# A change to a kernel

A Trainium2 kernel in raw Bass. Each change is traced through the code before it is run; then its result is given, and at the end why.

## The inputs

From the reference program:

~~~python
kernel_name = 'mk_gnn_preln_d1_gnn_r8_ac0864'
_drawn_inputs = setup_inputs
def setup_inputs(seed: int=0):
    np.random.seed(seed)
    _w = jnp.asarray
    def _rec_inputs():
        import jax
        import jax.numpy as jnp
        _gk = jax.random.key(seed)
        x = -0.0005121 + 1.001 * jax.random.normal(jax.random.fold_in(_gk, 1), (12500, 64), jnp.float32)
        src = jax.random.randint(jax.random.fold_in(_gk, 2), (200000,), 0, 12500, jnp.int32)
        dst = jnp.minimum((12500 * jax.random.uniform(jax.random.fold_in(_gk, 3), (200000,)) ** 2.0).astype(jnp.int32), 99999)
        _o = jnp.argsort(dst, stable=True)
        src = src[_o]
        dst = dst[_o]
        return (x, src, dst)
    x, src, dst = _rec_inputs()
    def _L0_gnn_setup():
        import jax, jax.numpy as jnp
        import numpy as np
        N_NODES = 6250
        N_EDGES = 100000
        D_FEAT = 64
        D_HID = 128
        key = jax.random.key(seed)
        k_hid, k_w1, k_w2, k_src, k_dst = jax.random.split(key, 5)
        hid = jax.random.normal(k_hid, (N_NODES, D_FEAT), dtype=jnp.float32)
        W1 = jax.random.normal(k_w1, (2 * D_FEAT, D_HID), dtype=jnp.float32) * (1.0 / np.sqrt(2 * D_FEAT))
        b1 = jnp.zeros((D_HID,), dtype=jnp.float32)
        W2 = jax.random.normal(k_w2, (D_HID, D_FEAT), dtype=jnp.float32) * (1.0 / np.sqrt(D_HID))
        b2 = jnp.zeros((D_FEAT,), dtype=jnp.float32)
        src_idx = jax.random.randint(k_src, (N_EDGES,), 0, N_NODES, dtype=jnp.int64 if jax.config.jax_enable_x64 else jnp.int32)
        dst_idx = jax.random.randint(k_dst, (N_EDGES,), 0, N_NODES, dtype=jnp.int64 if jax.config.jax_enable_x64 else jnp.int32)
        return {'hid': hid, 'W1': W1, 'b1': b1, 'W2': W2, 'b2': b2, 'src_idx': src_idx, 'dst_idx': dst_idx}
    _L0_gnn_all = _L0_gnn_setup()
    _L0_gnn_in = {k: v for k, v in _L0_gnn_all.items() if k in ('W1', 'b1', 'W2', 'b2')}
    del _L0_gnn_all
    return {'x': x, 'src': src, 'dst': dst, 'L0_gnn_W1': _L0_gnn_in['W1'], 'L0_gnn_b1': _L0_gnn_in['b1'], 'L0_gnn_W2': _L0_gnn_in['W2'], 'L0_gnn_b2': _L0_gnn_in['b2']}
def setup_inputs(seed=0):
    import zlib
    import numpy as np
    out = dict(_drawn_inputs(seed))
    spreads = {'L0_gnn_b1': (0.0, 0.1), 'L0_gnn_b2': (0.0, 0.1)}
    factors = {}
    for name, (base, spread) in spreads.items():
        noise = np.random.default_rng([zlib.crc32(name.encode()), seed]).standard_normal(out[name].shape)
        drawn = base * np.exp(spread * noise) if base else spread * noise
        out[name] = jnp.asarray(drawn.astype(out[name].dtype))
    for name, factor in factors.items():
        out[name] = (out[name] * factor).astype(out[name].dtype)
    return out
~~~

## The kernel

This version passes the check below. Parts that the changes do not touch are left out, as marked.

~~~python
from contextlib import ExitStack
import concourse.bass as bass
from concourse import mybir
F32 = mybir.dt.float32
BF16 = mybir.dt.bfloat16
I32 = mybir.dt.int32
ALU = mybir.AluOpType
ACT = mybir.ActivationFunctionType
AX = mybir.AxisListType
NODES, FEAT, HID, EDGES = 12500, 64, 128, 200000
EPS = 1e-5
NP = 125
# ... lines 13 to 15 left out
SPLIT = 112
XT = 20
# ... lines 18 to 41 stand in the diff
    q_table = nc.dram_tensor("q_table", [NODES + WIN, HID], F32).ap()
    ctx = ExitStack()
    with ctx:
        def sb(name, shape, dt=F32):
            return ctx.enter_context(nc.sbuf_tensor(name, shape, dt))
        def sem(name):
            return ctx.enter_context(nc.semaphore(name))
        def sems(names):
            return [sem(n) for n in names.split()]
# ... lines 51 to 61 stand in the diff
        def of_area(rows, at, k, cols, **dims):
            return area[0:rows, at + k * cols:at + (k + 1) * cols].rearrange("p (a b) -> p a b", **dims)
# ... lines 64 to 70 left out
        acc = sb("acc", [128, ACOLS])
        NE = QT * QE
        src_i, dst_i, src_f, dst_f = (acc[:, k * NE:(k + 1) * NE] for k in range(4))
        src_i, dst_i = (a.bitcast(I32).rearrange("p (t e) -> p t e", t=QT) for a in (src_i, dst_i))
        src_f, dst_f = (a.rearrange("p (t e) -> p t e", t=QT) for a in (src_f, dst_f))
        low = sb("low", [128, QT])
        high = sb("high", [128, QT])
        span = sb("span", [128, QT])
        spans_i = sb("spans_i", [1, QT * 128], I32)
        widest = sb("widest", [1, 1], I32)
# ... lines 81 to 116 stand in the diff
        consts, pads, w1_zero, zeroed, w_in, b1_in, w2_in, b2_in, src_in, dst_in, q_pad = sems(
            "consts pads w1_zero zeroed w_in b1_in w2_in b2_in src_in dst_in q_pad")
        dst_cast, src_cast, low_done, base_psum, base_done, windows, dst_psum, src_psum, dst_table, src_table = sems(
            "dst_cast src_cast low_done base_psum base_done windows dst_psum src_psum dst_table src_table")
        x_in = [sem(f"x_in{n}") for n in range(LOADS)]
        total_done, mean_done, centred_done, sq_done, ss_done, std_done, rstd_done, h_done = sems(
            "total_done mean_done centred_done sq_done ss_done std_done rstd_done h_done")
        ht_psum, ht_done, p_psum, q_psum, p_staged, q_staged = sems("ht_psum ht_done p_psum q_psum p_staged q_staged")
        p_out, q_out = ([sem(f"{table}_out{k}") for k in range(STAGES)] for table in "pq")
# ... lines 126 to 159 stand in the diff
            with eng.If(most_nodes < WIN):
                fast()
            with eng.Else():
                general()
# ... lines 164 to 169 left out
        def items(eng, per_quad, per_window, after=None):
            count_items = eng.alloc_register("items")
            eng.reg_mov(count_items, 1)
            eng.wait_ge(windows_counted, 1)
            with eng.Fori(0, QUADS) as n:
                if per_quad:
                    per_quad(n)
                quad_windows = eng.value_load(windows_of[0:1, bass.ds(n, 1)], min_val=0, max_val=MOST)
                with eng.Fori(0, quad_windows) as j:
                    per_window(n, j, eng.snap(count_items))
                    eng.reg_add(count_items, count_items, 1)
                if after:
                    after(n)
# ... lines 183 to 190 stand in the diff
                at = (QT - 1) * 128 * QE
                rows = FULL - (QT - 1) * 128
                sp.dma_start(to[:, 0:QT - 1, :],
# ... lines 194 to 199 stand in the diff
                s = slice(n * XT, (n + 1) * XT)
                sp.dma_start(xs[0:SPLIT, s, :], x_v[0:SPLIT, s, :]).then_inc(x_in[n], 16)
                sp.dma_start(xs[SPLIT:NP, s, :], x_v[SPLIT:NP, s, :]).then_inc(x_in[n], 16)
# ... lines 203 to 209 left out
            for table, staged, stored, first in ((p_v, p_staged, p_out, 0), (q_v, q_staged, q_out, GROUPS)):
                for n in range(GROUPS):
# ... lines 212 to 214 left out
                    sp.dma_start(table[0:SPLIT, s, :], stage[k][0:SPLIT]).then_inc(stored[k], 16)
                    sp.dma_start(table[SPLIT:NP, s, :], stage[k][SPLIT:NP]).then_inc(stored[k], 16)
            for k in range(STAGES):
                sp.wait_ge(q_out[k], q_all_out[k])
# ... lines 219 to 231 stand in the diff
                    at = window_start(sp, low_n, j)
                    sp.wait_ge(item_done, m)
                    sp.dma_start(qw[:, 0, :], q_table[bass.ds(at, WIN), :]).then_inc(w_loaded, 16)
# ... lines 235 to 244 left out
            sp.wait_ge(out_done, 32 * (len(STORES) - 1))
        @block.gpsimd
        def _(pool):
# ... lines 248 to 255 stand in the diff
            nc.gpsimd.affine_select(out=ident[:, :], in_=ident[:, :], compare_op=ALU.not_equal, fill=1.0,
                                    base=0, pattern=[[-1, 128]], channel_multiplier=1).then_inc(consts, 1)
# ... lines 258 to 263 stand in the diff
            nc.gpsimd.iota(shift[:, :], pattern=[[WIN, MOST]], base=0, channel_multiplier=0,
                           allow_small_or_imprecise_dtypes=True).then_inc(consts, 1)
# ... lines 266 to 277 left out
                c = centred[n % CENTRED]
                nc.gpsimd.tensor_tensor(squares[:, n % 2], c, c, ALU.mult).then_inc(sq_done, 1)
# ... lines 280 to 310 stand in the diff
                nc.gpsimd.tensor_tensor(xs[:, s, :], xs[:, s, :], scaled[:, m], ALU.add).then_inc(added_done, 1)
        @block.scalar
# ... lines 313 to 325 stand in the diff
                                     scale=1.0 / FEAT).then_inc(std_done, 1)
            def ht_of(n):
# ... lines 328 to 344 left out
            for n in range(GROUPS + 2):
                if 1 <= n < GROUPS:
                    root_of(n)
                if 1 <= n <= GROUPS:
# ... lines 349 to 436 stand in the diff
                act.wait_ge(o_psum, b + 1)
                for t in range(BT):
# ... lines 439 to 441 left out
        def _(dve):
# ... lines 443 to 461 left out
            def rel_of(t):
                dve.wait_ge(dst_psum, t + 1)
                w = base[:, 128 * t:128 * (t + 1)].rearrange("e (o q) -> e o q", o=1)
# ... lines 465 to 471 stand in the diff
                dve.wait_ge(dst_cast, 1)
                nc.vector.tensor_reduce(high[:, 0:QT - 1], dst_f[:, 0:QT - 1, :], AX.X, ALU.max)
                nc.vector.scalar_tensor_tensor(real[:, :], dst_f[:, QT - 1, :], float(PAD), dst_f[:, QT - 1, :],
                                               ALU.is_lt, ALU.mult).then_inc(real_done, 1)
            def spans():
                dve.wait_ge(real_done, 1)
# ... lines 478 to 486 stand in the diff
                    sum_squares(n)
# ... lines 488 to 492 left out
                    normalise(n - 1)
# ... lines 494 to 499 stand in the diff
            nc.vector.tensor_reduce(widest[:, :], spans_i[:, 0:QUADS], AX.X, ALU.max).then_inc(widest_done, 1)
            dve.wait_ge(base_done, 1)
            nc.vector.tensor_copy(base_i[:, :], base[0:1, :]).then_inc(windows, 1)
            dve.wait_ge(b1_in, 16)
            for n in range(GROUPS):
# ... lines 505 to 510 left out
                for m, t, w in parts(GT):
                    nc.vector.tensor_tensor(stage[k][:, t:t + w, :],
                                            rows_bank[n % 2][m][0:NP, 0:HID * w].rearrange("p (t h) -> p t h", t=w),
                                            b1_all[:, :].unsqueeze(1).to_broadcast([NP, w, HID]),
# ... lines 515 to 576 stand in the diff
                nc.vector.tensor_scalar(windows_of[:, :], spans_i[:, :], WIN.bit_length() - 1, None,
# ... lines 578 to 585 left out
                def window_general(n, j, m):
                    low_n = dve.value_load(base_i[0:1, bass.ds(n, 1)], min_val=0, max_val=NODES - 1)
                    at = window_start(dve, low_n, j)
                    v, c = acc[:, bass.ds(at, WIN)], count[:, bass.ds(at, WIN)]
# ... lines 590 to 605 stand in the diff
                dve.sem_inc(all_added, 1)
# ... lines 607 to 609 left out
            for b in range(BATCHES):
# ... lines 611 to 613 left out
                for t in range(BT * b, BT * (b + 1)):
                    nc.vector.scalar_tensor_tensor(xs[:, t, :], bank[b % 8][0:NP, 128 * (t % BT):128 * (t % BT) + FEAT],
                                                   inverse[:, t:t + 1], xs[:, t, :],
                                                   ALU.mult, ALU.add).then_inc(res_done, 1)
        @block.tensor
# ... lines 619 to 628 stand in the diff
            def transpose_h(n):
# ... lines 630 to 632 left out
                for i in range(GT // 2):
                    last = nc.tensor.transpose(h_bank[i // 4][:, NP * (i % 4):NP * (i % 4 + 1)],
# ... lines 635 to 667 left out
            for n in range(GROUPS):
# ... lines 669 to 673 left out
                if n < QT:
# ... lines 675 to 678 left out
                    transposed(dst_f, n, bank[n % 2], dst_psum)
# ... lines 680 to 766 stand in the diff
            for b in range(BATCHES):
                if b >= 8:
                    if b - 8 in SHARED:
                        pe.wait_ge(scaled_done, BT * shared(b - 7))
                    else:
# ... lines 772 to 778 stand in the diff
    import numpy as _np
# ... lines 780 to 792 left out
~~~

## The check

Each version is built for the chip and then run in the instruction-level simulator with its race detector on. The run must end, and the outputs must be finite and agree with the reference within bounds. A version can fail by a data race, a semaphore race, a deadlock, NaN or inf, wrong values, a read of memory that it has not written, or a refusal by the build. The simulator fills memory that was never written with NaN and refuses most reads of bytes that still belong to an earlier tile.

## Change 1, to the kernel above

~~~diff
--- before.py
+++ after.py
@@ -18,24 +18,25 @@
 LOADS = NT // XT
 GC = GT * FEAT
 WIN = 128
-QE = 512
+ROWS = 128
+QE = 4 * ROWS
 QUADS = -(-EDGES // QE)
 FULL = EDGES // QE
 REST = EDGES - FULL * QE
-CHUNKS = -(-EDGES // 128)
+CHUNKS = -(-EDGES // ROWS)
 QT = -(-QUADS // 128)
-RING = 12
+RING = 16
+WINDOWS = 8
+FAR = 255.0
 PAD = 65535
 MOST = NODES // WIN + 2
 ACOLS = 12800
-LEAD = 9
-MEMBERS = 4
+MEMBERS = 3
 BT = 4
 BATCHES = NT // BT
 STORES = (0, 6, 12, 18, 23, BATCHES)
 SHARED = tuple(range(1, 22, 2))
 EARLY = 4
-LAG = 4
 CENTRED, HS, STAGES = 4, 3, 3
 def gnn_kernel(nc, x, src, dst, W1, b1, W2, b2, out):
     p_table = nc.dram_tensor("p_table", [NODES, HID], F32).ap()
@@ -51,11 +52,12 @@
         ident = sb("ident", [128, 128])
         ident16 = sb("ident16", [128, 128], BF16)
         columns = sb("columns", [128, WIN])
+        rows_f = sb("rows_f", [128, 1])
         ones16 = sb("ones16", [128, 1], BF16)
         w1 = sb("w1", [128, 2, 2, HID])
         b1_all = sb("b1_all", [NP, HID])
-        w2 = sb("w2", [HID, 128])
-        b2_row = sb("b2_row", [1, 128])
+        w2 = sb("w2", [HID, FEAT])
+        b2_row = sb("b2_row", [1, FEAT])
         xs = sb("xs", [NP, NT, FEAT])
         area = sb("area", [128, ACOLS])
         count = area[0:1, :]
@@ -81,36 +83,30 @@
         shift = sb("shift", [128, MOST])
         base = sb("base", [128, QT * 128])
         base_i = sb("base_i", [1, QT * 128], I32)
-        src_e = sb("src_e", [128, QT * QE], I32)
-        rel_e = sb("rel_e", [128, QT * QE])
-        idx = sb("idx", [128, RING, 4], I32)
+        src_e = sb("src_e", [128, QT * 512], I32)
+        rel_e = sb("rel_e", [128, QT * 512])
+        rel_q = sb("rel_q", [128, QT, QE], BF16)
         g = sb("g", [128, RING, 4 * HID])
-        qw = sb("qw", [WIN, RING, HID])
+        qw = sb("qw", [WIN, WINDOWS, HID])
         rows = g[:, :, :].rearrange("p k c -> p (k c)")
         scaled = rows[0:NP, :].rearrange("p (b t f) -> p b t f", t=BT, f=FEAT)
         centred = [rows[0:NP, k * GC:(k + 1) * GC].rearrange("p (t f) -> p t f", t=GT) for k in range(CENTRED)]
-        windows_of = g[0:1, 1, :].bitcast(I32)
         member = sb("member", [128, MEMBERS, 4, WIN])
+        windows_of = member[0:1, 1, :, :].rearrange("o c w -> o (c w)").bitcast(I32)
         squares = member[0:NP, 0:3, :, :].rearrange("p k c w -> p (k c w)")[:, 0:2 * GC] \
             .rearrange("p (k t f) -> p k t f", k=2, t=GT)
-        member16 = sb("member16", [128, MEMBERS, 4, WIN], BF16)
-        spread = sb("spread", [WIN, 2, 4, 128])
-        z = sb("z", [128, 2, 4 * HID])
-        r = sb("r", [128, 2, 4 * HID])
+        spread = sb("spread", [WIN, 2, 512])
         most, inverse = mean, total
         count_t = b1_all[:, 0:NT]
-        sums_u = w1[:, 0, :, :]
-        sums_c = spans_i.bitcast(F32)[:, :].rearrange("o (k w) -> o k w", w=WIN)
-        zeros = spread[:, 1, 3, :]
-        real = r[:, 0, :]
+        zeros = spread[:, 1, 384:512]
+        real = spread[:, 0, 0:QE]
         bank = [ctx.enter_context(nc.psum_tensor(f"bank{i}", [128, 512], F32)) for i in range(8)]
-        z_bank, u_bank, t_bank = bank[0:2], bank[2:4], [bank[4 + k][:, :].bitcast(BF16) for k in (0, 1)]
-        c_bank = bank[6:8]
+        z_bank, u_bank, row_bank = bank[0:2], bank[2:4], bank[4:6]
         h_bank, rows_bank = bank[0:2], [bank[2:5], bank[5:8]]
-        rows_ready, rows_in, rows_used, w_loaded, m_made, m_copied, m_turned, m_spread, q_spread, z_made, r_made, \
-            u_made, u_moved, c_moved, v_made, v_added, item_done, all_added = sems(
-                "rows_ready rows_in rows_used w_loaded m_made m_copied m_turned m_spread q_spread z_made r_made "
-                "u_made u_moved c_moved v_made v_added item_done all_added")
+        rows_in, rows_used, w_loaded, m_made, m_turned, m_spread, q_spread, z_made, r_made, \
+            u_made, v_added, item_done, all_added = sems(
+                "rows_in rows_used w_loaded m_made m_turned m_spread q_spread z_made r_made "
+                "u_made v_added item_done all_added")
         high_done, real_done, span_done, span_psum, span_done_i, widest_done, windows_shifted, windows_counted = sems(
             "high_done real_done span_done span_psum span_done_i widest_done windows_shifted windows_counted")
         eps_there = sem("eps_there")
@@ -126,34 +122,29 @@
         all_out = [32 * len(range(k, GROUPS, STAGES)) for k in range(STAGES)]
         q_all_out = [32 * len(range((k - GROUPS) % STAGES, GROUPS, STAGES)) for k in range(STAGES)]
         v_zero, count_zero = sems("v_zero count_zero")
-        idx_ready, member_done, member16_done, t_psum, c_psum, spread_done, zq_done, z_done, r_done, u_psum, v_psum, \
-            v_done, c_done, c_copied, u_copied = sems(
-                "idx_ready member_done member16_done t_psum c_psum spread_done zq_done z_done r_done u_psum v_psum "
-                "v_done c_done c_copied u_copied")
+        row_table, member_done, row_done, spread_done, zq_done, z_done, r_done, u_psum, v_done, c_done = sems(
+            "row_table member_done row_done spread_done zq_done z_done r_done u_psum v_done c_done")
         gathered = [sem(f"gathered{k}") for k in range(RING)]
-        window_in = [sem(f"window_in{k}") for k in range(RING)]
-        b2_zero, count_in, most_done, inverse_done, o_psum, scaled_done, added_done, res_done, out_done = sems(
-            "b2_zero count_in most_done inverse_done o_psum scaled_done added_done res_done out_done")
+        window_in = [sem(f"window_in{k}") for k in range(WINDOWS)]
+        count_in, most_done, inverse_done, o_psum, scaled_done, added_done, res_done, out_done = sems(
+            "count_in most_done inverse_done o_psum scaled_done added_done res_done out_done")
         block = ctx.enter_context(nc.Block())
         x_v = x.rearrange("(p t) f -> p t f", t=NT)
         out_v = out.rearrange("(p t) f -> p t f", t=NT)
         p_v = p_table.rearrange("(p t) h -> p t h", t=NT)
         q_v = q_table[0:NODES, :].rearrange("(p t) h -> p t h", t=NT)
         def columns_of(table, t):
-            return table[:, QE * t:QE * (t + 1)].rearrange("e (q c) -> e c q", c=4)
+            return table[0:ROWS, 512 * t:512 * (t + 1)].rearrange("e (q c) -> e c q", c=4)
         def tile_of(b):
-            return b[:, :].rearrange("e (c q) -> e c q", c=4)
+            return b[0:ROWS, :].rearrange("e (c q) -> e c q", c=4)
+        def chunk(of, k, c):
+            return of[:, k, ROWS * c:ROWS * (c + 1)]
+        def ones_and_zeros(k, c):
+            return member[0:ROWS, k, c, :].bitcast(BF16).rearrange("e (w h) -> e w h", h=2)[:, :, 1]
         def parts(rows):
             return [(m, 4 * m, min(4, rows - 4 * m)) for m in range(-(-rows // 4))]
-        def rounds(eng, first, last, step):
-            whole = (last - first) // RING
-            with eng.Fori(0, whole) as i:
-                for j in range(first, first + RING):
-                    step(i * RING + j, j % RING, i + j // RING)
-            for n in range(first + whole * RING, last):
-                step(n, n % RING, n // RING)
         def chunks_of(n):
-            return CHUNKS - 4 * n if isinstance(n, int) and n == QUADS - 1 else 4
+            return CHUNKS - 4 * n if n == QUADS - 1 else 4
         def if_one_window(eng, fast, general):
             eng.wait_ge(widest_done, 1)
             most_nodes = eng.value_load(widest[0:1, 0:1], min_val=0, max_val=NODES - 1)
@@ -183,8 +174,6 @@
             return eng.snap(count_items)
         def shared(b):
             return sum(k < b for k in SHARED)
-        def done(n):
-            return n + (1 + RING)
         @block.sync
         def _(sp):
             def load_edges(what, to, loaded):
@@ -194,6 +183,8 @@
                              what[0:at].rearrange("(t p e) -> p t e", p=128, e=QE)).then_inc(loaded, 16)
                 sp.dma_start(to[0:rows, QT - 1, :],
                              what[at:at + rows * QE].rearrange("(p e) -> p e", e=QE)).then_inc(loaded, 16)
+                if not REST:
+                    return
                 sp.dma_start(to[rows:rows + 1, QT - 1, 0:REST],
                              what[FULL * QE:EDGES].rearrange("(p e) -> p e", p=1)).then_inc(loaded, 16)
             for n in range(LOADS):
@@ -219,13 +210,14 @@
             sp.dma_start(count.rearrange("o (p c) -> o p c", p=128), zeros[:, 0:ACOLS // 128]).then_inc(count_zero, 16)
             sp.wait_ge(q_pad, 16)
             sp.wait_ge(windows, 1)
-            def load_window(n, k, use):
-                sp.wait_ge(zq_done, done(n - RING))
-                at = sp.value_load(base_i[0:1, bass.ds(n, 1)], min_val=0, max_val=NODES - 1)
-                sp.dma_start(qw[:, k, :], q_table[bass.ds(at, WIN), :]).then_inc(window_in[k], 16)
             def fast():
-                rounds(sp, 0, QUADS, load_window)
-                sp.wait_ge(c_done, done(QUADS - 1))
+                for n in range(QUADS):
+                    k = n % WINDOWS
+                    if n >= WINDOWS:
+                        sp.wait_ge(zq_done, n - WINDOWS + 1)
+                    at = sp.value_load(base_i[0:1, n:n + 1], min_val=0, max_val=NODES - 1)
+                    sp.dma_start(qw[:, k, :], q_table[bass.ds(at, WIN), :]).then_inc(window_in[k], 16)
+                sp.wait_ge(c_done, QUADS)
             def general():
                 def load_general(n, j, m):
                     low_n = sp.value_load(base_i[0:1, bass.ds(n, 1)], min_val=0, max_val=NODES - 1)
@@ -248,8 +240,6 @@
             nc.gpsimd.memset(src_i[:, QT - 1, :], 0).then_inc(pads, 1)
             nc.gpsimd.memset(dst_i[:, QT - 1, :], PAD).then_inc(pads, 1)
             nc.gpsimd.memset(w1[:, :, :, :], 0.0).then_inc(w1_zero, 1)
-            nc.gpsimd.memset(w2[:, :], 0.0).then_inc(w1_zero, 1)
-            nc.gpsimd.memset(b2_row[:, :], 0.0).then_inc(b2_zero, 1)
             nc.gpsimd.memset(eps[:, :], EPS).then_inc(eps_there, 1)
             nc.gpsimd.memset(ident[:, :], 0.0).then_inc(consts, 1)
             pool.wait_ge(consts, 1)
@@ -258,6 +248,8 @@
             pool.wait_ge(consts, 2)
             nc.gpsimd.tensor_copy(ident16[:, :], ident[:, :]).then_inc(consts, 1)
             nc.gpsimd.iota(columns[:, :], pattern=[[1, WIN]], base=0, channel_multiplier=0,
+                           allow_small_or_imprecise_dtypes=True).then_inc(consts, 1)
+            nc.gpsimd.iota(rows_f[:, :], pattern=[[0, 1]], base=0, channel_multiplier=1,
                            allow_small_or_imprecise_dtypes=True).then_inc(consts, 1)
             nc.gpsimd.memset(ones16[:, :], 1.0).then_inc(consts, 1)
             nc.gpsimd.memset(zeros[:, :], 0.0).then_inc(zeroed, 1)
@@ -280,31 +272,33 @@
             for n in range(GROUPS):
                 centre(n)
                 square(n)
-            for k in range(1, STAGES):
+            for k in range(STAGES):
                 pool.wait_ge(p_out[k], all_out[k])
-            def gather(n, k, use):
-                ready = pool.to_reg(n + 1)
-                pool.wait_ge(p_out[0], all_out[0])
-                pool.wait_ge(idx_ready, ready)
+            pool.wait_ge(src_table, QT)
+            def gather(n):
+                k = n % RING
+                if n >= RING:
+                    pool.wait_ge(u_psum, n - RING + 1)
                 for j in range(chunks_of(n)):
                     nc.gpsimd.indirect_dma_start(
-                        out=g[:, k, j * HID:(j + 1) * HID], out_offset=None, in_=p_table,
-                        in_offset=bass.IndirectOffsetOnAxis(ap=idx[:, k, j:j + 1], axis=0)).then_inc(gathered[k], 16)
+                        out=g[0:ROWS, k, j * HID:(j + 1) * HID], out_offset=None, in_=p_table,
+                        in_offset=bass.IndirectOffsetOnAxis(ap=src_e[0:ROWS, 4 * n + j:4 * n + j + 1], axis=0))\
+                        .then_inc(gathered[k], 16)
+            def fast():
+                for n in range(RING, QUADS):
+                    gather(n)
             def general():
                 first_rows_in(pool)
-                def gather_general(n):
-                    ready = pool.to_reg(n + 1)
-                    pool.wait_ge(p_out[0], all_out[0])
-                    pool.wait_ge(rows_ready, ready)
+                for n in range(QUADS):
+                    pool.wait_ge(rows_used, n + 1)
                     for j in range(4):
                         nc.gpsimd.indirect_dma_start(
-                            out=g[:, 0, j * HID:(j + 1) * HID], out_offset=None, in_=p_table,
-                            in_offset=bass.IndirectOffsetOnAxis(ap=idx[:, 0, j:j + 1], axis=0)).then_inc(rows_in, 16)
-                with pool.Fori(0, QUADS) as n:
-                    gather_general(n)
+                            out=g[0:ROWS, 0, j * HID:(j + 1) * HID], out_offset=None, in_=p_table,
+                            in_offset=bass.IndirectOffsetOnAxis(ap=src_e[0:ROWS, 4 * n + j:4 * n + j + 1], axis=0))\
+                            .then_inc(rows_in, 16)
             for n in range(RING):
-                gather(n, n, 0)
-            if_one_window(pool, lambda: rounds(pool, RING, QUADS, gather), general)
+                gather(n)
+            if_one_window(pool, fast, general)
             for m, b in enumerate(SHARED):
                 s = slice(BT * b, BT * (b + 1))
                 pool.wait_ge(scaled_done, BT * (m + 1))
@@ -313,13 +307,12 @@
         def _(act):
             nc.scalar.preload_act_table(ACT.Sqrt)
             act.dma_start(b1_all[:, :], b1.rearrange("(o h) -> o h", o=1).to_broadcast([NP, HID])).then_inc(b1_in, 16)
-            act.wait_ge(w1_zero, 2)
+            act.wait_ge(w1_zero, 1)
             for half in (0, 1):
                 act.dma_start(w1[FEAT * half:FEAT * (half + 1), half, :, :],
                               W1.rearrange("(a f) h -> f a h", a=2)).then_inc(w_in, 16)
-            act.dma_start(w2[:, 0:FEAT], W2).then_inc(w2_in, 16)
-            act.wait_ge(b2_zero, 1)
-            act.dma_start(b2_row[:, 0:FEAT], b2.rearrange("(o f) -> o f", o=1)).then_inc(b2_in, 16)
+            act.dma_start(w2[:, :], W2).then_inc(w2_in, 16)
+            act.dma_start(b2_row[:, :], b2.rearrange("(o f) -> o f", o=1)).then_inc(b2_in, 16)
             def root_of(n):
                 act.wait_ge(ss_done, n + 1)
                 nc.scalar.activation(stats[:, n % 2, 1, :], stats[:, n % 2, 0, :], ACT.Sqrt, bias=eps[:, :],
@@ -349,88 +342,26 @@
                     ht_of(n - 1)
                 if n >= 2:
                     p_of(n - 2)
-            act.wait_ge(src_table, QT)
-            for n in range(RING):
-                nc.scalar.copy(idx[:, n, :], src_e[:, n * 4:n * 4 + 4]).then_inc(idx_ready, 1)
             act.wait_ge(base_psum, 1)
             nc.scalar.copy(base[:, :], bank[0][:, :]).then_inc(base_done, 1)
             act.wait_ge(dst_table, QT)
             act.wait_ge(zeroed, 1)
+            act.wait_ge(row_table, QT)
             nc.scalar.copy(acc[:, :], zeros[:, 0:1].to_broadcast([128, ACOLS])).then_inc(v_zero, 1)
-            for credit in (member16_done, spread_done, r_done, c_copied, u_copied):
-                act.sem_inc(credit, RING)
-            def indices_of(n, k):
-                act.wait_ge(z_done, done(n - RING))
-                nc.scalar.copy(idx[:, k, :], src_e[:, bass.ds(n * 4, 4)]).then_inc(idx_ready, 1)
-            def spread_of(n, k, use):
-                act.wait_ge(t_psum, done(n))
-                act.wait_ge(zq_done, done(n - 2))
-                w = 128 * chunks_of(n)
-                nc.scalar.copy(spread[:, k % 2, :, :].rearrange("p c e -> p (c e)")[:, 0:w],
-                               t_bank[k % 2][:, 0:w]).then_inc(spread_done, 1)
-            def copy_counts(n, k, use):
-                act.wait_ge(c_psum, done(n))
-                act.wait_ge(v_psum, done(n - 4))
-                act.wait_ge(c_done, done(n - 4))
-                nc.scalar.copy(sums_c[:, k % 4, :], c_bank[k % 2][0:1, 0:WIN]).then_inc(c_copied, 1)
-            def copy_sums(n, k, use):
-                act.wait_ge(u_psum, done(n))
-                act.wait_ge(v_psum, done(n - 2))
-                nc.scalar.copy(sums_u[:, k % 2, :], u_bank[k % 2][:, 0:WIN]).then_inc(u_copied, 1)
-            def relu(n, k, use):
-                w = HID * chunks_of(n)
-                act.wait_ge(z_done, done(n))
-                act.wait_ge(u_psum, done(n - 2))
-                nc.scalar.activation(r[:, k % 2, 0:w], z[:, k % 2, 0:w], ACT.Relu).then_inc(r_done, 1)
-            def member16_of(n, k, use):
-                act.wait_ge(member_done, done(n))
-                act.wait_ge(u_psum, done(n - MEMBERS))
-                c = chunks_of(n)
-                nc.scalar.copy(member16[:, k % MEMBERS, 0:c, :],
-                               member[:, k % MEMBERS, 0:c, :]).then_inc(member16_done, 1)
-            def quads(n, k, use):
-                here = isinstance(n, int)
-                if not here or RING <= n + LEAD < QUADS:
-                    indices_of(n + LEAD, (k + LEAD) % RING)
-                if here and n == 2:
-                    act.wait_ge(q_pad, 16)
-                    act.wait_ge(count_zero, 16)
-                if not here or 1 <= n <= QUADS:
-                    spread_of(n - 1, (k - 1) % RING, 0)
-                if here and n == 1:
-                    act.wait_ge(span_done_i, 1)
-                    act.wait_ge(widest_done, 1)
-                if not here or 1 <= n <= QUADS:
-                    copy_counts(n - 1, (k - 1) % RING, 0)
-                if not here or 3 <= n <= QUADS + 2:
-                    copy_sums(n - 3, (k - 3) % RING, 0)
-                if not here or 2 <= n <= QUADS + 1:
-                    relu(n - 2, (k - 2) % RING, 0)
-                if not here or n < QUADS:
-                    member16_of(n, k, 0)
             def fast():
-                for n in range(LAG):
-                    quads(n, n, 0)
-                rounds(act, LAG, QUADS - LEAD, quads)
-                for n in range(QUADS - LEAD, QUADS + LAG):
-                    quads(n, n % RING, n // RING)
+                for n in range(QUADS):
+                    w = HID * chunks_of(n)
+                    act.wait_ge(z_done, n + 1)
+                    nc.scalar.activation(g[0:ROWS, n % RING, 0:w], g[0:ROWS, n % RING, 0:w], ACT.Relu)\
+                        .then_inc(r_done, 1)
             def general():
                 first_rows_in(act)
-                def indices_general(n):
-                    act.wait_ge(rows_used, n + 1)
-                    nc.scalar.copy(idx[:, 0, :], src_e[:, bass.ds(n * 4, 4)]).then_inc(rows_ready, 1)
                 def window_general(n, j, m):
-                    act.wait_ge(m_made, m)
-                    nc.scalar.copy(member16[:, 0, :, :], member[:, 0, :, :]).then_inc(m_copied, 1)
                     act.wait_ge(m_turned, m)
-                    nc.scalar.copy(spread[:, 0, :, :].rearrange("p c e -> p (c e)"), t_bank[0][:, 0:512])\
-                        .then_inc(m_spread, 1)
+                    nc.scalar.copy(spread[:, 0, 0:QE], row_bank[0][:, 0:QE]).then_inc(m_spread, 1)
                     act.wait_ge(z_made, m)
-                    nc.scalar.activation(r[:, 0, :], z[:, 0, :], ACT.Relu).then_inc(r_made, 1)
-                    act.wait_ge(u_made, m)
-                    nc.scalar.copy(sums_u[:, 0, :], u_bank[0][:, 0:WIN]).then_inc(u_moved, 1)
-                    nc.scalar.copy(sums_c[:, 0, :], c_bank[0][0:1, 0:WIN]).then_inc(c_moved, 1)
-                items(act, indices_general, window_general)
+                    nc.scalar.activation(g[0:ROWS, 2, :], g[0:ROWS, 1, :], ACT.Relu).then_inc(r_made, 1)
+                items(act, None, window_general)
             if_one_window(act, fast, general)
             act.wait_ge(inverse_done, 1)
             for m, b in enumerate(SHARED):
@@ -465,7 +396,7 @@
                 nc.vector.tensor_tensor(columns_of(rel_e, t), tile_of(bank[t % 2]), w.to_broadcast([128, 4, 128]),
                                         ALU.subtract).then_inc(dst_table, 1)
             def smallest():
-                dve.wait_ge(dst_in, 48)
+                dve.wait_ge(dst_in, 48 if REST else 32)
                 nc.vector.tensor_copy(dst_f, dst_i).then_inc(dst_cast, 1)
                 nc.vector.tensor_reduce(low[:, :], dst_i, AX.X, ALU.min).then_inc(low_done, 1)
             def largest():
@@ -478,9 +409,14 @@
                 nc.vector.tensor_reduce(high[:, QT - 1:QT], real[:, :], AX.X, ALU.max).then_inc(high_done, 1)
                 dve.wait_ge(high_done, 1)
                 nc.vector.tensor_tensor(span[:, :], high[:, :], low[:, :], ALU.subtract).then_inc(span_done, 1)
+            def rows_of():
+                dve.wait_ge(low_done, 1)
+                for t in range(QT):
+                    nc.vector.tensor_scalar(rel_q[:, t, :], dst_f[:, t, :], low[:, t:t + 1], FAR,
+                                            ALU.subtract, ALU.min).then_inc(row_table, 1)
             mean_of(0)
             mean_of(1)
-            dve.wait_ge(src_in, 48)
+            dve.wait_ge(src_in, 48 if REST else 32)
             nc.vector.tensor_copy(src_f, src_i).then_inc(src_cast, 1)
             for n in range(GROUPS + 1):
                 if n < GROUPS:
@@ -494,6 +430,7 @@
             smallest()
             largest()
             spans()
+            rows_of()
             dve.wait_ge(span_psum, 1)
             nc.vector.tensor_copy(spans_i[:, :], bank[1][0:1, :]).then_inc(span_done_i, 1)
             dve.wait_ge(span_done_i, 1)
@@ -515,62 +452,56 @@
                                             ALU.add).then_inc(q_staged, 1)
                 if n < QT:
                     rel_of(n)
-            for credit in (member_done, z_done, v_done, c_done):
-                dve.sem_inc(credit, RING)
-            def members_of(n, k, use):
-                dve.wait_ge(u_psum, done(n - MEMBERS))
-                dve.wait_ge(member16_done, done(n - MEMBERS))
-                for j in range(chunks_of(n)):
-                    last = nc.vector.tensor_scalar(member[:, k % MEMBERS, j, :], columns[:, :],
-                                                   rel_e[:, bass.ds(n * 4 + j, 1)], None, ALU.is_equal)
-                last.then_inc(member_done, 1)
-            def add_rows(n, k, use):
+            def spread_of(n):
+                w = ROWS * chunks_of(n)
+                dve.wait_ge(row_done, n + 1)
+                if n >= 2:
+                    dve.wait_ge(zq_done, n - 1)
+                nc.vector.tensor_scalar(spread[:, n % 2, 0:w], row_bank[n % 2][:, 0:w], rows_f[:, :], None,
+                                        ALU.is_equal).then_inc(spread_done, 1)
+            def members_of(n):
+                if n >= MEMBERS:
+                    dve.wait_ge(u_psum, n - MEMBERS + 1)
+                nc.vector.tensor_tensor(member[0:ROWS, n % MEMBERS, :, :],
+                                        columns[0:ROWS, :].unsqueeze(1).to_broadcast([ROWS, 4, WIN]),
+                                        rel_e[0:ROWS, 4 * n:4 * n + 4].unsqueeze(2).to_broadcast([ROWS, 4, WIN]),
+                                        ALU.is_equal).then_inc(member_done, 1)
+            def add_rows(n):
                 w = HID * chunks_of(n)
-                dve.wait_ge(zq_done, done(n))
-                dve.wait_ge(gathered[k], use * 64 + 16 * chunks_of(n))
-                dve.wait_ge(r_done, done(n - 2))
-                nc.vector.tensor_tensor(z[:, k % 2, 0:w], z_bank[k % 2][:, 0:w], g[:, k, 0:w],
-                                        ALU.add).then_inc(z_done, 1)
-            def window_of(n, of):
-                at = dve.value_load(base_i[0:1, bass.ds(n, 1)], min_val=0, max_val=NODES - 1)
-                return of[:, bass.ds(at, WIN)]
-            def add_counts(n, k, use):
-                c = window_of(n, count)
-                dve.wait_ge(c_copied, done(n))
-                dve.wait_ge(c_done, done(n - 1))
-                nc.vector.tensor_tensor(c, c, sums_c[:, k % 4, :], ALU.add).then_inc(c_done, 1)
-            def add_products(n, k, use):
-                v = window_of(n, acc)
-                dve.wait_ge(v_psum, done(n))
-                dve.wait_ge(v_done, done(n - 1))
-                nc.vector.tensor_tensor(v, v, u_bank[k % 2][:, 2 * WIN:3 * WIN], ALU.add).then_inc(v_done, 1)
+                rows_n = g[0:ROWS, n % RING, 0:w]
+                dve.wait_ge(zq_done, n + 1)
+                dve.wait_ge(gathered[n % RING], n // RING * 64 + 16 * chunks_of(n))
+                nc.vector.tensor_tensor(rows_n, z_bank[n % 2][0:ROWS, 0:w], rows_n, ALU.add).then_inc(z_done, 1)
+            def add_sums(n):
+                at = dve.value_load(base_i[0:1, n:n + 1], min_val=0, max_val=NODES - 1)
+                v, c = acc[:, bass.ds(at, WIN)], count[:, bass.ds(at, WIN)]
+                dve.wait_ge(u_psum, n + 1)
+                if n:
+                    dve.wait_ge(v_done, n)
+                nc.vector.tensor_tensor(v, v, u_bank[n % 2][:, 0:WIN], ALU.add).then_inc(v_done, 1)
+                if n:
+                    dve.wait_ge(c_done, n)
+                nc.vector.tensor_tensor(c, c, u_bank[n % 2][0:1, WIN:2 * WIN], ALU.add).then_inc(c_done, 1)
             def scales():
                 dve.wait_ge(count_in, 16)
                 nc.vector.tensor_scalar(most[:, :], count_t[:, :], 1.0, None, ALU.max).then_inc(most_done, 1)
                 dve.wait_ge(most_done, 1)
                 nc.vector.reciprocal(inverse[:, :], most[:, :]).then_inc(inverse_done, 1)
-            def quads(n, k, use):
-                here = isinstance(n, int)
-                if not here or n < QUADS:
-                    members_of(n, k, 0)
-                if here and n == 1:
-                    dve.wait_ge(count_zero, 16)
-                if not here or 1 <= n <= QUADS:
-                    add_counts(n - 1, (k - 1) % RING, 0)
-                if not here or 2 <= n <= QUADS + 1:
-                    add_rows(n - 2, (k - 2) % RING, use - (1 if k < 2 else 0))
-                if here and n == QUADS + 1:
-                    scales()
-                if here and n == 4:
-                    dve.wait_ge(v_zero, 1)
-                if not here or n >= 4:
-                    add_products(n - 4, (k - 4) % RING, 0)
             def fast():
-                for n in range(LAG):
-                    quads(n, n, 0)
-                rounds(dve, LAG, QUADS - LEAD, quads)
-                for n in range(QUADS - LEAD, QUADS + LAG):
-                    quads(n, n % RING, n // RING)
+                dve.wait_ge(count_zero, 16)
+                dve.wait_ge(v_zero, 1)
+                spread_of(0)
+                members_of(0)
+                for n in range(QUADS + 2):
+                    if n + 1 < QUADS:
+                        spread_of(n + 1)
+                    if n < QUADS:
+                        add_rows(n)
+                    if n + 1 < QUADS:
+                        members_of(n + 1)
+                    if n >= 2:
+                        add_sums(n - 2)
+                scales()
             def general():
                 first_rows_in(dve)
                 dve.wait_ge(span_done_i, 1)
@@ -590,16 +521,18 @@
                     gathers = dve.to_reg((n + 1) * 64)
                     dve.wait_ge(item_done, m)
                     for k in range(4):
-                        last = nc.vector.tensor_scalar(member[:, 0, k, :], columns[:, :], shift[:, bass.ds(j, 1)],
-                                                       rel_e[:, bass.ds(n * 4 + k, 1)], ALU.add, ALU.is_equal)
+                        last = nc.vector.tensor_scalar(member[0:ROWS, 0, k, :], columns[0:ROWS, :],
+                                                       shift[0:ROWS, bass.ds(j, 1)],
+                                                       rel_e[0:ROWS, bass.ds(n * 4 + k, 1)], ALU.add, ALU.is_equal)
                     last.then_inc(m_made, 1)
                     dve.wait_ge(q_spread, m)
                     dve.wait_ge(rows_in, gathers)
-                    nc.vector.tensor_tensor(z[:, 0, :], z_bank[0][:, :], g[:, 0, :], ALU.add).then_inc(z_made, 1)
-                    dve.wait_ge(v_made, m)
-                    nc.vector.tensor_tensor(v, v, u_bank[0][:, 2 * WIN:3 * WIN], ALU.add).then_inc(v_added, 1)
+                    nc.vector.tensor_tensor(g[0:ROWS, 1, :], z_bank[0][0:ROWS, :], g[0:ROWS, 0, :],
+                                            ALU.add).then_inc(z_made, 1)
+                    dve.wait_ge(u_made, m)
+                    nc.vector.tensor_tensor(v, v, u_bank[0][:, 0:WIN], ALU.add).then_inc(v_added, 1)
                     dve.wait_ge(v_added, m)
-                    nc.vector.tensor_tensor(c, c, sums_c[:, 0, :], ALU.add).then_inc(item_done, 1)
+                    nc.vector.tensor_tensor(c, c, u_bank[0][0:1, WIN:2 * WIN], ALU.add).then_inc(item_done, 1)
                 def quad_done(n):
                     dve.sem_inc(rows_used, 1)
                 dve.wait_ge(item_done, items(dve, None, window_general, quad_done))
@@ -619,10 +552,10 @@
         def _(pe):
             def transposed(table, t, to, psum):
                 for c in range(4):
-                    last = nc.tensor.transpose(to[:, 128 * c:128 * (c + 1)], table[:, t, 128 * c:128 * (c + 1)],
+                    last = nc.tensor.transpose(to[0:ROWS, 128 * c:128 * (c + 1)], table[:, t, ROWS * c:ROWS * (c + 1)],
                                                ident[:, :])
                 last.then_inc(psum, 1)
-            pe.wait_ge(consts, 5)
+            pe.wait_ge(consts, 6)
             pe.wait_ge(src_cast, 1)
             for t in range(QT):
                 transposed(src_f, t, bank[2 + t], src_psum)
@@ -680,87 +613,63 @@
             pe.wait_ge(w2_in, 16)
             pe.wait_ge(b2_in, 16)
             pe.wait_ge(q_staged, 3 * GROUPS)
-            for credit in (t_psum, c_psum, zq_done, u_psum, v_psum):
-                pe.sem_inc(credit, RING)
-            def spread_q(n, k, use):
-                pe.wait_ge(spread_done, done(n))
-                pe.wait_ge(window_in[k], use * 16 + 16)
-                pe.wait_ge(z_done, done(n - 2))
-                for j in range(chunks_of(n)):
-                    last = nc.tensor.matmul(z_bank[k % 2][:, HID * j:HID * (j + 1)], spread[:, k % 2, j, :],
-                                            qw[:, k, :], start=True, stop=True)
+            pe.wait_ge(row_table, QT)
+            def broadcast_rows(n):
+                w = ROWS * chunks_of(n)
+                if n >= 2:
+                    pe.wait_ge(spread_done, n - 1)
+                nc.tensor.matmul(row_bank[n % 2][:, 0:w], ident16[:, n % 128:n % 128 + 1].to_broadcast([128, 128]),
+                                 rel_q[:, n // 128, 0:w], start=True, stop=True).then_inc(row_done, 1)
+            def spread_q(n):
+                pe.wait_ge(spread_done, n + 1)
+                pe.wait_ge(window_in[n % WINDOWS], 16 * (n // WINDOWS + 1))
+                if n >= 2:
+                    pe.wait_ge(z_done, n - 1)
+                for c in range(chunks_of(n)):
+                    last = nc.tensor.matmul(z_bank[n % 2][0:ROWS, HID * c:HID * (c + 1)], chunk(spread, n % 2, c),
+                                            qw[:, n % WINDOWS, :], start=True, stop=True)
                 last.then_inc(zq_done, 1)
-            def sum_edges(n, k, use):
-                pe.wait_ge(r_done, done(n))
-                pe.wait_ge(v_done, done(n - 2))
-                sums = u_bank[k % 2]
-                chunks = chunks_of(n)
+            def sum_rows(to, rows_n, k, chunks):
                 for c in range(chunks):
-                    last = nc.tensor.matmul(sums[:, 0:WIN], r[:, k % 2, HID * c:HID * (c + 1)],
-                                            member[:, k % MEMBERS, c, :], start=c == 0, stop=c == chunks - 1)
-                last.then_inc(u_psum, 1)
-            def transpose_members(n, k, use):
-                pe.wait_ge(member16_done, done(n))
-                pe.wait_ge(spread_done, done(n - 2))
-                for c in range(chunks_of(n)):
-                    last = nc.tensor.transpose(t_bank[k % 2][:, 128 * c:128 * (c + 1)], member16[:, k % MEMBERS, c, :],
-                                               ident16[:, :])
-                last.then_inc(t_psum, 1)
-                pe.wait_ge(c_copied, done(n - 2))
-                for c in range(chunks_of(n)):
-                    last = nc.tensor.matmul(c_bank[k % 2][0:1, 0:WIN], ones16[:, :], member16[:, k % MEMBERS, c, :],
-                                            start=c == 0, stop=c == chunks_of(n) - 1)
-                last.then_inc(c_psum, 1)
-            def to_v(k, of_sums, of_counts):
-                nc.tensor.matmul(u_bank[k][:, 2 * WIN:3 * WIN], w2[:, :], of_sums, start=True, stop=False)
-                return nc.tensor.matmul(u_bank[k][:, 2 * WIN:3 * WIN], b2_row[:, :], of_counts, start=False, stop=True)
-            def add_to_v(n, k, use):
-                pe.wait_ge(u_copied, done(n))
-                pe.wait_ge(c_copied, done(n))
-                to_v(k % 2, sums_u[:, k % 2, :], sums_c[:, k % 4, :]).then_inc(v_psum, 1)
-            def quads(n, k, use):
-                here = isinstance(n, int)
-                if not here or 1 <= n <= QUADS:
-                    spread_q(n - 1, (k - 1) % RING, use - (0 if k else 1))
-                if not here or 2 <= n <= QUADS + 1:
-                    sum_edges(n - 2, (k - 2) % RING, 0)
-                if not here or n < QUADS:
-                    transpose_members(n, k, 0)
-                if not here or 3 <= n <= QUADS + 2:
-                    add_to_v(n - 3, (k - 3) % RING, 0)
+                    nc.tensor.matmul(to[0:1, WIN:2 * WIN], ones16[0:ROWS, :], ones_and_zeros(k, c),
+                                     start=c == 0, stop=c == chunks - 1)
+                for c in range(chunks):
+                    last = nc.tensor.matmul(to[:, 0:WIN], rows_n[:, HID * c:HID * (c + 1)], member[0:ROWS, k, c, :],
+                                            start=c == 0, stop=c == chunks - 1)
+                return last
+            def sum_edges(n):
+                pe.wait_ge(member_done, n + 1)
+                pe.wait_ge(r_done, n + 1)
+                if n >= 2:
+                    pe.wait_ge(c_done, n - 1)
+                sum_rows(u_bank[n % 2], g[0:ROWS, n % RING, :], n % MEMBERS, chunks_of(n)).then_inc(u_psum, 1)
             def fast():
-                for n in range(LAG):
-                    quads(n, n, 0)
-                rounds(pe, LAG, QUADS - LEAD, quads)
-                for n in range(QUADS - LEAD, QUADS + LAG):
-                    quads(n, n % RING, n // RING)
-                pe.wait_ge(v_done, done(QUADS - 1))
-                pe.wait_ge(c_done, done(QUADS - 1))
+                broadcast_rows(0)
+                for n in range(QUADS + 1):
+                    if n + 1 < QUADS:
+                        broadcast_rows(n + 1)
+                    if n < QUADS:
+                        spread_q(n)
+                    if n >= 1:
+                        sum_edges(n - 1)
+                pe.wait_ge(v_done, QUADS)
+                pe.wait_ge(c_done, QUADS)
             def general():
                 def window_general(n, j, m):
                     loads = pe.to_reg(m * 16)
-                    pe.wait_ge(m_copied, m)
+                    pe.wait_ge(m_made, m)
                     for c in range(4):
-                        last = nc.tensor.transpose(t_bank[0][:, 128 * c:128 * (c + 1)], member16[:, 0, c, :],
-                                                   ident16[:, :])
+                        last = nc.tensor.transpose(row_bank[0][:, ROWS * c:ROWS * (c + 1)], member[0:ROWS, 0, c, :],
+                                                   ident[0:ROWS, 0:ROWS])
                     last.then_inc(m_turned, 1)
                     pe.wait_ge(m_spread, m)
                     pe.wait_ge(w_loaded, loads)
                     for c in range(4):
-                        last = nc.tensor.matmul(z_bank[0][:, HID * c:HID * (c + 1)], spread[:, 0, c, :], qw[:, 0, :],
-                                                start=True, stop=True)
+                        last = nc.tensor.matmul(z_bank[0][0:ROWS, HID * c:HID * (c + 1)], chunk(spread, 0, c),
+                                                qw[:, 0, :], start=True, stop=True)
                     last.then_inc(q_spread, 1)
                     pe.wait_ge(r_made, m)
-                    for c in range(4):
-                        nc.tensor.matmul(u_bank[0][:, 0:WIN], r[:, 0, HID * c:HID * (c + 1)], member[:, 0, c, :],
-                                         start=c == 0, stop=c == 3)
-                    for c in range(4):
-                        last = nc.tensor.matmul(c_bank[0][0:1, 0:WIN], ones16[:, :], member16[:, 0, c, :],
-                                                start=c == 0, stop=c == 3)
-                    last.then_inc(u_made, 1)
-                    pe.wait_ge(u_moved, m)
-                    pe.wait_ge(c_moved, m)
-                    to_v(0, sums_u[:, 0, :], sums_c[:, 0, :]).then_inc(v_made, 1)
+                    sum_rows(u_bank[0], g[0:ROWS, 2, :], 0, 4).then_inc(u_made, 1)
                 items(pe, None, window_general)
                 pe.wait_ge(all_added, 1)
             if_one_window(pe, fast, general)
@@ -772,7 +681,9 @@
                         pe.wait_ge(res_done, BT * (b - 7 - shared(b - 7)))
                 for t in range(BT):
                     node = slice(BT * b + t, BT * b + t + (NP - 1) * NT + 1, NT)
-                    last = nc.tensor.transpose(bank[b % 8][0:NP, 128 * t:128 * (t + 1)], acc[:, node], ident[:, :])
+                    to = bank[b % 8][0:NP, 128 * t:128 * t + FEAT]
+                    nc.tensor.matmul(to, acc[:, node], w2[:, :], start=True, stop=False)
+                    last = nc.tensor.matmul(to, count[:, node], b2_row[:, :], start=False, stop=True)
                 last.then_inc(o_psum, 1)
 _INS = ["x", "src", "dst", "L0_gnn_W1", "L0_gnn_b1", "L0_gnn_W2", "L0_gnn_b2"]
 def kernel(**inputs):
~~~

### Trace

1. The hunks, in order.
- Constants: `ROWS`, `RING` 12→16, `WINDOWS=8`, `FAR=255.0`, `MEMBERS` 4→3, with `LEAD` and `LAG` gone.
- Buffers: `rows_f`, bf16 `rel_q`, narrower `w2` and `b2_row`, a smaller `qw`. `z`, `r`, `member16` and `idx` are gone. `windows_of` moves into `member` slot 1, `real` into `spread` slot 0, and `zeros` is `spread[:, 1, 384:512]`.
- Banks: `row_bank` is 4 and 5. `c_bank` and `t_bank` go.
- Semaphores: credits and `done()` go. `row_table` and `row_done` arrive.
- SP: unrolled window loads. Pool: `rows_f` iota, gathers indexed from `src_e`. ACT: only the relu stays in the loop.
- DVE: `rows_of`, `spread_of`, `members_of`, `add_rows`, `add_sums`. PE: `broadcast_rows`, `spread_q`, `sum_rows`. The final stage applies `w2` and `b2_row` to `acc` and `count`.

2. Sizes. QE=512, QUADS=391, FULL=390, REST=320, CHUNKS=1563, QT=4, so `chunks_of(390)`=3. Per partition `g` grows 8192 B and `rel_q` adds 4096. `z`, `r` and `member16` free 4096 each, and `member` and `qw` 2048 each. SBUF use shrinks, so space is settled.

3. Is `rel_q` exact? `dst_f - low` capped at 255 is an integer below 256, exact in bf16. A pad becomes 255 and matches no row of `rows_f` (0..127). Unused partitions of the last tile hold PAD minus PAD, 0, so no NaN enters the K=128 product. For n=390 the selector is `ident16` column 6 and the data is `rel_q[:, 3, 0:384]`. The output is at most 512 fp32, one bank. Values hold.

4. Are the constants ready? Pool increments `consts` for ident, affine, ident16, columns, `rows_f` and ones16, making 6, with shift the seventh. `pe.wait_ge(consts, 6)` precedes `row_done`, and on the fast path DVE reads `rows_f` and `columns` only after `row_done`. This closes.

5. Which branch runs? The density of dst near 12500 is about 8 edges per node, so 512 edges span about 64 nodes, under 128. The fast path runs. `first_rows_in` is left out and bears only on the other path.

6. Counts. `ones_and_zeros` takes h=1 of each fp32 pair: the upper half of 1.0 is 0x3F80, bf16 one. In `sum_rows` the count group at columns 128..255 closes before the sum group's start clears the bank's bits. The PSUM page says bits are cleared and not data, so the counts stay readable.

7. Loop by hand. PE: rows 0, rows 1, `spread_q(0)`; rows 2 (needs `spread_done` 1), `spread_q(1)`, `sum_edges(0)`. DVE: spread 0, members 0, spread 1, add 0, members 1; spread 2 (needs `row_done` 3, `zq_done` 1), add 1, members 2; spread 3, add 2, members 3 (needs `u_psum` 1), sums 0. `sum_edges(2)` needs `c_done` 1, given at DVE trip 2. A middle trip, n=100: `members_of(101)` needs `u_psum` 99, which is `sum_edges(98)` at PE trip 99. Last: `add_sums(390)` at trip 392 needs `u_psum` 391, issued at PE trip 391. No cycle appears.

8. Rings. `gather(16)` waits `u_psum` 1, the end of slot 0's last read. n=390 uses slot 6: 24*64+48, the full count. Window 8 waits `zq_done` 1, and `window_in` expects 16*(n//8+1). `src_e` is covered by `pool.wait_ge(src_table, QT)`. These close.

9. Banks at the start. `spread_q(0)` writes bank 0 after `window_in`, which follows SP's wait on `windows`, which follows `base_done`; bank 1's copy to `spans_i` is earlier on DVE. `broadcast_rows(0)` writes bank 4 after `q_staged` 3*GROUPS. Orders exist.

10. `acc` holds `dst_f` and is zeroed only after `dst_table` and `row_table` reach QT. `add_sums(0)` reads `base_i` after `zq_done` 1, itself behind `windows`. Both close.

11. Who still reads `zeros` when `spread` slot 1 is reused? `spread_of(1)` writes `spread[:, 1, 0:512]`, covering `zeros` in 384:512. Three readers come into question: ACT's zeroing copy, SP's `count_zero` DMA and the q-pad transfer. DVE waits `count_zero` 16 and `v_zero` 1 first, so two are closed.

12. The third. The old ACT stream had, before `spread_of(1)`, both `act.wait_ge(q_pad, 16)` and `act.wait_ge(count_zero, 16)`. The diff deletes the first with its block. The padding of `q_table` is WIN by HID, 128 by 128, exactly the shape of `zeros`. The q_pad DMA itself is in lines left out, so its source is an inference from the shape and that old wait.

13. Is there another route from q_pad to DVE? SP issues the count DMA and only then does `sp.wait_ge(q_pad, 16)`, so `count_zero` carries nothing of that wait. The path through `window_in` and `zq_done` would carry it, but `spread_of(1)` waits only `row_done` 2. Its `if n >= 2` skips `zq_done`, and PE issues `broadcast_rows(1)` ahead of `spread_q(0)`. `row_table`, `q_staged` and `v_zero` have no printed tie to q_pad. The Trainium skill's page "DMA: Bandwidth & Descriptors" says that sharing a queue does not order the completion of two DMAs; only the full semaphore count does. So no printed wait on `q_pad` itself stands between q_pad's read of `zeros` and DVE's write in `spread_of(1)`. In time, the transfer probably ends long before.

14. Final stage. `acc[:, node]` is [128,125], `w2` [128,64]; the bias product has K=1 from `count`. The largest node index is 12499. Groups in a bank close one after another, and the DVE reads 64 columns at 128t. Values agree by linearity.

15. Weighing. Values, counts and progress hold on the fast path. The one open place is the dropped q_pad wait before slot 1 of `spread` is overwritten. If the left-out transfer reads `zeros` and nothing orders that read before the write, the detector reports a data race there. The doubt is that those lines are not printed. The forecast leans to the race.

Verdict before the run: it fails with a data race (chance of passing: 48 in 100).

### Result

The version passed the check.

## Why change 1 passed

A near version deadlocked:

~~~text
DeadlockException: Deadlock detected!
simulate(): machine quiescent with 18 timeline(s) still parked — deadlock:
  core 0 I-16372: parked on SemWait { wait: SyncWait { sync_type: semaphore, id: 124, ant_name: Some("w1_zero"), wait_mode: sem_ge_imm, wait_value: Some(2), wait_reg: None }, receive_overhead_ns: 4 }
  core 0 I-17415: parked on SemWait { wait: SyncWait { sync_type: semaphore, id: 153, ant_name: Some("std_done"), wait_mode: sem_ge_imm, wait_value: Some(1), wait_reg: None }, receive_overhead_ns: 7 }
[cut]
~~~

From that version to this one:

~~~diff
--- before.py
+++ after.py
@@ -308,5 +308,5 @@
             nc.scalar.preload_act_table(ACT.Sqrt)
             act.dma_start(b1_all[:, :], b1.rearrange("(o h) -> o h", o=1).to_broadcast([NP, HID])).then_inc(b1_in, 16)
-            act.wait_ge(w1_zero, 2)
+            act.wait_ge(w1_zero, 1)
             for half in (0, 1):
                 act.dma_start(w1[FEAT * half:FEAT * (half + 1), half, :, :],
~~~

The place where the near version broke is a count changed on two engines. The change deletes `nc.gpsimd.memset(w2[:, :], 0.0).then_inc(w1_zero, 1)`, because `w2` is now `[HID, FEAT]` and the load of `W2` fills it. Only the memset of `w1` still increments `w1_zero`, so it ends at 1. ACT's `act.wait_ge(w1_zero, 1)` matches that and still holds the two `W1` loads behind the memset of `w1`. The `b2_zero` memset and its wait go together.

The near version kept `act.wait_ge(w1_zero, 2)`. Its message shows I-16372 parked on `w1_zero` with value 2, which no printed increment can reach. ACT then never reaches its square roots, so I-17415 stays parked on `std_done` 1. The other parked entries are cut; likely they follow from the same stop. The rule, that a wait must not ask for more than all increments together give, comes from the code and the message.

The order between the q_pad transfer and `spread_of(1)` is not shown by any printed wait on `q_pad` itself. The check reported no race there, and that settles nothing about the chip.

The trace in hindsight. No step visited `w1_zero`. Step 1 left the deleted memsets and the changed wait out of its list, so the place where the near version hung was never counted. The printed code shows one increment against `act.wait_ge(w1_zero, 1)`.

Step 12 took the source of the q_pad transfer from a matching shape, `zeros` being 128 by 128, and from the old ACT wait, and rightly called it an inference. Step 15 went wrong in its weight: it made that inference the leading forecast, and it called this the one open place although `w1_zero` had not been counted. What the print supports is narrower: the deleted `act.wait_ge(q_pad, 16)` removed one known order, while neither the transfer's source nor the absence of another order was established. Step 13 itself noted that the transfer probably ends long before the overwrite.

The sizes in step 2, the `consts` count in step 4 and the loop counts in steps 7 and 8 recount correctly.

To carry over. When a change deletes an instruction that carries `then_inc`, recount all remaining increments of that semaphore and compare the total with every wait on it, on every engine. A race inferred from a removed wait needs the other access identified before it outweighs a clean trace.
